# A change to a kernel

A Trainium2 kernel in Tile for eight cores. Each change is traced through the code before it is run; then its result is given, and at the end why.

## The inputs

From the reference program:

~~~python
kernel_name = 'mk_macaron_d1_jaxref_r4_5a853a'
_drawn_inputs = setup_float32
def setup_float32(seed: int=0):
    np.random.seed(seed)
    _w = jnp.asarray
    def _L0_attn_setup():
        import jax, jax.numpy as jnp
        import numpy as np
        B, S, D, H = (2, 512, 256, 16)
        HD = D // H
        key = jax.random.key(0)
        ks = jax.random.split(key, 5)
        return {'x': jax.random.normal(ks[0], (B, S, D), dtype=jnp.float32), 'qkv_w': jax.random.normal(ks[1], (3 * D, D), dtype=jnp.float32) * (1.0 / np.sqrt(D)), 'qkv_b': jax.random.normal(ks[2], (3 * D,), dtype=jnp.float32) * 0.02, 'proj_w': jax.random.normal(ks[3], (D, D), dtype=jnp.float32) * (1.0 / np.sqrt(D)), 'proj_b': jax.random.normal(ks[4], (D,), dtype=jnp.float32) * 0.02}
    _L0_attn_in = _L0_attn_setup()
    def _L0_ffn_setup():
        import jax, jax.numpy as jnp
        import numpy as np
        TOP_K = 4
        CAP_FACTOR = 4
        def swiglu(x, w1, w2, w3):
            return jax.nn.silu(x @ w1) * (x @ w3) @ w2
        key = jax.random.key(0)
        ks = jax.random.split(key, 8)
        B, S, D, H, E = (2, 512, 256, 128, 32)
        Hs = 2 * H
        sd = lambda *sh: 1.0 / np.sqrt(sh[-2])
        x = jax.random.normal(ks[0], (B, S, D), dtype=jnp.float32)
        Wg = jax.random.normal(ks[1], (D, E), dtype=jnp.float32) * (1.0 / np.sqrt(D))
        W1 = jax.random.normal(ks[2], (E, D, H), dtype=jnp.float32) * (1.0 / np.sqrt(D))
        W3 = jax.random.normal(ks[3], (E, D, H), dtype=jnp.float32) * (1.0 / np.sqrt(D))
        W2 = jax.random.normal(ks[4], (E, H, D), dtype=jnp.float32) * (1.0 / np.sqrt(H))
        Ws1 = jax.random.normal(ks[5], (D, Hs), dtype=jnp.float32) * (1.0 / np.sqrt(D))
        Ws3 = jax.random.normal(ks[6], (D, Hs), dtype=jnp.float32) * (1.0 / np.sqrt(D))
        Ws2 = jax.random.normal(ks[7], (Hs, D), dtype=jnp.float32) * (1.0 / np.sqrt(Hs))
        return {'x': x, 'Wg': Wg, 'W1': W1, 'W2': W2, 'W3': W3, 'Ws1': Ws1, 'Ws2': Ws2, 'Ws3': Ws3}
    _L0_ffn_in = _L0_ffn_setup()
    _d = {'L0_attn_x': _L0_attn_in['x'], 'L0_attn_qkv_w': _L0_attn_in['qkv_w'], 'L0_attn_qkv_b': _L0_attn_in['qkv_b'], 'L0_attn_proj_w': _L0_attn_in['proj_w'], 'L0_attn_proj_b': _L0_attn_in['proj_b'], 'L0_ffn_Wg': _L0_ffn_in['Wg'], 'L0_ffn_W1': _L0_ffn_in['W1'], 'L0_ffn_W2': _L0_ffn_in['W2'], 'L0_ffn_W3': _L0_ffn_in['W3'], 'L0_ffn_Ws1': _L0_ffn_in['Ws1'], 'L0_ffn_Ws2': _L0_ffn_in['Ws2'], 'L0_ffn_Ws3': _L0_ffn_in['Ws3']}
    _x0 = _d['L0_attn_x']
    _d['L0_attn_x'] = jax.random.normal(jax.random.fold_in(jax.random.key(0), 1), (1, 4096, 256), dtype=_x0.dtype)
    del _x0
    return _d
def setup_float32(seed=0):
    import zlib
    import numpy as np
    out = dict(_drawn_inputs(seed))
    spreads = {}
    factors = {'L0_attn_proj_b': 3.162}
    for name, (base, spread) in spreads.items():
        noise = np.random.default_rng([zlib.crc32(name.encode()), seed]).standard_normal(out[name].shape)
        drawn = base * np.exp(spread * noise) if base else spread * noise
        out[name] = jnp.asarray(drawn.astype(out[name].dtype))
    for name, factor in factors.items():
        out[name] = (out[name] * factor).astype(out[name].dtype)
    return out
def setup_inputs():
    return {k: jnp.asarray(v).astype(jnp.bfloat16) for k, v in setup_float32(0).items()}
~~~

## The kernel

This version passes the check below. Parts that the changes do not touch are left out, as marked.

~~~python
import math
import concourse.bass as bass
import concourse.tile as tile
from concourse import mybir
from concourse.kernels.custom_comms.mesh import (
    tile_mesh_allgather_device,
    tile_mesh_alltoall_device,
)
F32 = mybir.dt.float32
BF16 = mybir.dt.bfloat16
ACTF = mybir.ActivationFunctionType
ALU = mybir.AluOpType
AX = mybir.AxisListType
GROUPS = [list(range(8))]
P = 128
NT = 4
D = 256
E = 32
NS = 32
CAP = 2048.0
EPS = 1e-5
LOG2E = 1.4426950408889634
YS = 128.0 * LOG2E * 0.25
SH = 35
YB = (127.0 - SH) * 128.0
LN3 = math.log(3.003) - SH * math.log(2.0)
MOE_SLOW = 0
ATT_SLOW = 0
I16 = mybir.dt.int16
I32 = mybir.dt.int32
def input_shard_spec():
    return {"L0_attn_x": (None, ("core_a", "core_b", "hbm"), None)}
def kernel(tc, ins, outs):
    nc = tc.nc
    out = outs[0]
    pid = nc.sync.partition_id()
    with (
        tc.sbuf_pool(name="const", bufs=1) as cp,
        tc.sbuf_pool(name="work", bufs=1) as wp,
    ):
        K = Kern(tc, nc, ins, out, pid, cp, wp)
        K.run()
class Kern:
    def __init__(self, tc, nc, ins, out, pid, cp, wp):
        self.tc, self.nc, self.ins, self.out, self.pid, self.cp, self.wp = tc, nc, ins, out, pid, cp, wp
    def consts(self):
        nc, cp = self.nc, self.cp
        ones = cp.tile([P, P], BF16, name="ones")
        nc.vector.memset(ones[:], 1.0)
        ident = cp.tile([P, P], BF16, name="ident")
        nc.gpsimd.affine_select(out=ident[:], in_=ones[:], pattern=[[-1, P]], compare_op=ALU.is_equal,
                                fill=0.0, base=0, channel_multiplier=1)
        tri = cp.tile([P, P], BF16, name="tri")
        nc.gpsimd.affine_select(out=tri[:], in_=ones[:], pattern=[[1, P]], compare_op=ALU.is_gt,
                                fill=0.0, base=0, channel_multiplier=-1)
        iota = cp.tile([P, NS, E], BF16, name="iota")
        nc.gpsimd.iota(iota[:], pattern=[[1, NS], [0, E]], base=1, channel_multiplier=0,
                       allow_small_or_imprecise_dtypes=True)
        self.ones, self.ident, self.tri, self.iota = ones, ident, tri, iota
        lts = cp.tile([P, 8, 8], F32, name="lts")
# ... lines 61 to 63 left out
        lt = cp.tile([P, 8], F32, name="lt")
        nc.sync.dma_start(out=lt[:], in_=lts[:].rearrange("p c r -> p (c r)")[:, bass.ds(self.pid * 8, 8)])
        self.lt = lt
        epst = cp.tile([P, 1], F32, name="epst")
        nc.vector.memset(epst[:], EPS)
        self.epst = epst
    def loads(self):
        nc, cp, ins = self.nc, self.cp, self.ins
        x = cp.tile([P, NT, D], BF16, name="x")
        nc.sync.dma_start(out=x[:], in_=ins["L0_attn_x"][0, :, :].rearrange("(t p) d -> p t d", p=P))
        wg = cp.tile([P, 2, E], BF16, name="wg")
        nc.scalar.dma_start(out=wg[:], in_=ins["L0_ffn_Wg"][:, :].rearrange("(p h) e -> p h e", h=2))
        self.x, self.wg = x, wg
        w1 = cp.tile([P, E, 2, P], BF16, name="w1")
        w3 = cp.tile([P, E, 2, P], BF16, name="w3")
        w2 = cp.tile([P, E, D], BF16, name="w2")
        ws1 = cp.tile([P, 2, D], BF16, name="ws1")
        ws3 = cp.tile([P, 2, D], BF16, name="ws3")
        ws2 = cp.tile([P, 2, D], BF16, name="ws2")
        self.w1, self.w2, self.w3, self.ws1, self.ws2, self.ws3 = w1, w2, w3, ws1, ws2, ws3
# ... lines 84 to 86 left out
        wr = cp.tile([96, D], BF16, name="wr")
        br = cp.tile([64, 1], BF16, name="br")
        bvr = cp.tile([1, 32], BF16, name="bvr")
# ... lines 90 to 95 left out
        pw = cp.tile([P, 2, D], BF16, name="pw")
        nc.sync.dma_start(out=pw[:], in_=ins["L0_attn_proj_w"][:, :].rearrange("(h p) d -> p h d", h=2))
        pb = cp.tile([1, D], BF16, name="pb")
        nc.sync.dma_start(out=pb[:], in_=ins["L0_attn_proj_b"][:].unsqueeze(0))
        self.wr, self.br, self.bvr, self.pw, self.pb = wr, br, bvr, pw, pb
        G = 4
        for g in range(0, E, G):
            nc.sync.dma_start(out=w1[:, g:g + G], in_=ins["L0_ffn_W1"][g:g + G].rearrange("e (p h) f -> p e h f", h=2))
            nc.sync.dma_start(out=w3[:, g:g + G], in_=ins["L0_ffn_W3"][g:g + G].rearrange("e (p h) f -> p e h f", h=2))
        nc.sync.dma_start(out=ws2[:], in_=ins["L0_ffn_Ws2"][:, :].rearrange("(h p) f -> p h f", h=2))
        for g in range(0, E, 2 * G):
            nc.sync.dma_start(out=w2[:, g:g + 2 * G], in_=ins["L0_ffn_W2"][g:g + 2 * G].rearrange("e p d -> p e d"))
    def layernorm(self, xin, name):
        nc, wp = self.nc, self.wp
        xn = wp.tile([P, NT, D], BF16, name="xn_" + name, tag="xn")
        st = wp.tile([P, NT, 6], F32, name="st_" + name, tag="st")
        mv = wp.tile([P, NT, 2], F32, name="mv_" + name, tag="mv")
        rs = wp.tile([P, NT], F32, name="rs_" + name, tag="rs")
        for t in range(NT):
            nc.vector.bn_stats(st[:, t, :], xin[:, t, :])
            nc.vector.bn_aggr(mv[:, t, :], st[:, t, :])
        nc.scalar.activation(rs[:], mv[:, :, 1], ACTF.Sqrt, bias=self.epst[:])
        nc.vector.reciprocal(rs[:], rs[:])
        for t in range(NT):
            nc.vector.tensor_scalar(xn[:, t, :], xin[:, t, :], mv[:, t, 0:1], rs[:, t:t + 1], ALU.subtract, ALU.mult)
        return xn
    def moe(self, xres, L, mid, shared, fin, send, after):
        nc, tc, wp = self.nc, self.tc, self.wp
        xn = self.layernorm(xres, "moe%d" % L)
        with (
            tc.psum_pool(name="mps%d" % L, bufs=6) as pp,
            tc.psum_pool(name="mpy%d" % L, bufs=2) as py,
            tc.sbuf_pool(name="msb%d" % L, bufs=1) as sp,
            tc.sbuf_pool(name="msr%d" % L, bufs=3) as sr,
        ):
            xnT = sp.tile([P, 2, NT * P], BF16, name="xnT")
            for h in range(2):
                pt = pp.tile([P, NT * P], BF16, name="pt", tag="mm")
# ... lines 134 to 139 left out
            lg = pp.tile([P, NT, E], F32, name="lg", tag="mm")
            for t in range(NT):
                for h in range(2):
                    nc.tensor.matmul(lg[:, t, :], lhsT=xnT[:, h, t * P:(t + 1) * P], rhs=self.wg[:, h, :],
                                     start=(h == 0), stop=(h == 1))
            top = sp.tile([P, NT, 8], F32, name="top")
            for t in range(NT):
                nc.vector.max(top[:, t, :], lg[:, t, :])
            mask = sp.tile([P, NT, E], BF16, name="mask")
            nc.vector.tensor_tensor(mask[:], lg[:], top[:, :, 3:4].to_broadcast([P, NT, E]), ALU.is_ge)
            ex = sp.tile([P, NT, E], F32, name="ex")
            nc.vector.tensor_tensor(ex[:], lg[:], top[:, :, 0:1].to_broadcast([P, NT, E]), ALU.subtract)
            nc.scalar.activation(ex[:], ex[:], ACTF.Exp)
            sm = sp.tile([P, NT], F32, name="sm")
            nc.vector.tensor_reduce(sm[:], ex[:], AX.X, ALU.add)
            nc.vector.reciprocal(sm[:], sm[:])
            pos = pp.tile([P, NT * E], F32, name="pos", tag="mm")
            nc.tensor.matmul(pos[:], lhsT=self.tri[:], rhs=mask[:].rearrange("p t e -> p (t e)"), start=True, stop=True)
            pos3 = pos[:].rearrange("p (t e) -> p t e", t=NT)
            cn = pp.tile([P, NT, E], F32, name="cn", tag="mm")
            nc.tensor.matmul(cn[:].rearrange("p t e -> p (t e)"), lhsT=self.ones[:], rhs=mask[:].rearrange("p t e -> p (t e)"),
                             start=True, stop=True)
            p1 = sp.tile([P, NT, E], BF16, name="p1")
            nc.vector.scalar_tensor_tensor(p1[:], pos3, 1.0, mask[:], ALU.add, ALU.mult)
            oh = sp.tile([P, NT, NS, E], BF16, name="oh")
            for t in range(NT):
                nc.vector.tensor_tensor(oh[:, t], p1[:, t:t + 1, :].to_broadcast([P, NS, E]), self.iota[:], ALU.is_equal)
            w = sp.tile([P, NT, E], F32, name="w")
            nc.vector.tensor_tensor(w[:], ex[:], mask[:], ALU.mult)
            wb = sp.tile([P, NT, E], BF16, name="wb")
            nc.vector.tensor_tensor(wb[:], w[:], sm[:].unsqueeze(2).to_broadcast([P, NT, E]), ALU.mult)
            ohw = sp.tile([P, NT, E, NS], BF16, name="ohw")
            for t in range(NT):
                nc.gpsimd.tensor_tensor(ohw[:, t], oh[:, t].rearrange("p s e -> p e s"),
                                        wb[:, t, :].unsqueeze(2).to_broadcast([P, E, NS]), ALU.mult)
            xg = sp.tile([P, 2, E, NT, NS], BF16, name="xg")
            k = 0
            for t in range(NT):
                for h in range(2):
                    for q in range(2):
                        pg = pp.tile([P, 16, E], F32, name="pg", tag="mm")
                        nc.tensor.matmul(pg[:], lhsT=xn[:, t, h::2], rhs=oh[:, t, 16 * q:16 * q + 16, :], start=True, stop=True)
                        dst = xg[:, h, :, t, 16 * q:16 * q + 16].rearrange("p e s -> p s e")
                        if k % 2 == 0:
                            nc.scalar.copy(dst, pg[:])
                        else:
                            nc.vector.tensor_copy(dst, pg[:])
                        k += 1
            cns = sp.tile([P, NT, E], F32, name="cns")
            nc.scalar.copy(cns[:], cn[:])
            own = sp.tile([P, E], F32, name="own")
            nc.gpsimd.tensor_tensor(own[:], cns[:, 0], cns[:, 1], ALU.add)
            nc.gpsimd.tensor_tensor(own[:], own[:], cns[:, 2], ALU.add)
            nc.gpsimd.tensor_tensor(own[:], own[:], cns[:, 3], ALU.add)
            call = sp.tile([P, 8, E], F32, name="call")
            tile_mesh_allgather_device(tc, call[:], own[:], "R p f -> S p R f", replica_groups=GROUPS)
            hs = sp.tile([P, 2, NT * P], BF16, name="hs")
            for f in range(2):
                p1s = pp.tile([P, NT * P], F32, name="p1s", tag="mm")
                p3s = pp.tile([P, NT * P], F32, name="p3s", tag="mm")
                for h in range(2):
                    nc.tensor.matmul(p1s[:], lhsT=self.ws1[:, h, f * P:(f + 1) * P], rhs=xnT[:, h, :], start=(h == 0), stop=(h == 1))
                for h in range(2):
                    nc.tensor.matmul(p3s[:], lhsT=self.ws3[:, h, f * P:(f + 1) * P], rhs=xnT[:, h, :], start=(h == 0), stop=(h == 1))
                sl = sr.tile([P, NT * P], BF16, name="sl", tag="sl")
                nc.scalar.activation(sl[:], p1s[:], ACTF.Silu)
                nc.vector.tensor_tensor(hs[:, f, :], sl[:], p3s[:], ALU.mult)
            hg = sp.tile([P, E, NT, NS], BF16, name="hg")
            for g in range(0, E, 4):
                p1g = pp.tile([P, 4, P], F32, name="p1g", tag="mm")
                p3g = pp.tile([P, 4, P], F32, name="p3g", tag="mm")
# ... lines 211 to 215 left out
                sl = sr.tile([P, NT * P], BF16, name="sl", tag="sl")
                nc.scalar.activation(sl[:], p1g[:].rearrange("p a b -> p (a b)"), ACTF.Silu)
                nc.vector.tensor_tensor(hg[:, g:g + 4].rearrange("p e t s -> p (e t s)"), sl[:],
                                        p3g[:].rearrange("p a b -> p (a b)"), ALU.mult)
            if L == 0:
                xr = sp.tile([P, NT, D], F32, name="xr")
# ... lines 222 to 226 left out
            ohT = sp.tile([P, NT, 8, P], BF16, name="ohT")
            ET = mybir.EngineType
            obs, ys = {}, {}
            def down(t):
                for q in range(2):
                    po = pp.tile([P, 4, P], BF16, name="po", tag="mm")
                    for g in range(4):
                        e0 = 4 * (4 * q + g)
                        nc.tensor.transpose(po[:, g, :], ohw[:, t, e0:e0 + 4, :].rearrange("p e s -> p (e s)"), self.ident[:])
                    if q == 0:
                        nc.vector.tensor_copy(ohT[:, t, 4 * q:4 * q + 4, :], po[:])
                    else:
                        nc.scalar.copy(ohT[:, t, 4 * q:4 * q + 4, :], po[:])
                obs[t] = sr.tile([P, 8, D], BF16, name="ob", tag="ob")
                for g0 in range(0, 8, 2):
                    pd = pp.tile([P, 2, D], F32, name="pd", tag="mm")
                    for g2 in range(2):
                        for j in range(4):
                            nc.tensor.matmul(pd[32 * j:32 * j + 32, g2, :], lhsT=hg[:, 4 * (g0 + g2) + j, t, :],
                                             rhs=self.w2[:, 4 * (g0 + g2) + j, :], start=True, stop=True,
                                             skip_group_check=True, tile_position=(0, 32 * j))
                    if g0 == 2 or (g0 == 6 and L == 1):
                        nc.vector.tensor_copy(obs[t][:, g0:g0 + 2, :], pd[:])
                    else:
                        nc.scalar.copy(obs[t][:, g0:g0 + 2, :], pd[:])
            def scatter(t):
                y = py.tile([P, D], F32, name="y", tag="y")
                for f in range(2):
                    nc.tensor.matmul(y[:], lhsT=hs[:, f, t * P:(t + 1) * P], rhs=self.ws2[:, f, :], start=(f == 0), stop=False)
                for g in range(8):
                    nc.tensor.matmul(y[:], lhsT=ohT[:, t, g, :], rhs=obs[t][:, g, :], start=False, stop=(g == 7))
                fin(t, y, xr)
            with (
                tc.collective(replica_groups=GROUPS, shared_outs=[x[:] for x in shared], sems=NT) as cc,
                tc.manual_schedule(engines={ET.PE, ET.Activation, ET.DVE, ET.Pool}),
            ):
                def bcast(t):
                    own = send(t, pp)
                    inc = cc.remote_dma_broadcast_einops(shared[t][:], own, remote_sem=cc.sems[t], repeat="R p f -> S p R f")
                    return inc
                def wait(t, inc):
                    cc.wait_inc(cc.sems[t], inc, acquire=[shared[t][:]])
                    after(t, pp)
                down(0)
                down(1)
                scatter(0)
                down(2)
                i0 = bcast(0)
                scatter(1)
                down(3)
                i1 = bcast(1)
                scatter(2)
                wait(0, i0)
                i2 = bcast(2)
                scatter(3)
                wait(1, i1)
                i3 = bcast(3)
                wait(2, i2)
                wait(3, i3)
    def moe_dense_if(self, sp, pp, py, sr, xr, ohw, xnT, p1, wb, cns, call):
        nc, tc = self.nc, self.tc
        ET = mybir.EngineType
        tot = sp.tile([P, E], F32, name="tot")
        nc.vector.tensor_reduce(tot[:], call[:].rearrange("p r e -> p e r"), AX.X, ALU.add)
        mx = sp.tile([P, 2], F32, name="mx")
        nc.vector.tensor_reduce(mx[:, 0:1], cns[:].rearrange("p t e -> p (t e)"), AX.X, ALU.max)
        nc.vector.tensor_reduce(mx[:, 1:2], tot[:], AX.X, ALU.max)
        nc.vector.tensor_scalar(mx[:, 0:1], mx[:, 0:1], float(NS), None, ALU.is_gt)
        nc.vector.tensor_scalar(mx[:, 1:2], mx[:, 1:2], CAP, None, ALU.is_gt)
        over = sp.tile([P, 1], I32, name="over")
        nc.vector.tensor_tensor(over[:], mx[:, 0:1], mx[:, 1:2], ALU.add)
        v = nc.values_load(over[0:1, 0:1], min_val=0, max_val=2)
        with tc.If(v > MOE_SLOW):
            bp = sp.tile([P, E], F32, name="bp")
            bt = sp.tile([P, E, 8], F32, name="bt")
            nc.vector.tensor_tensor(bt[:], call[:].rearrange("p r e -> p e r"), self.lt[:].unsqueeze(1).to_broadcast([P, E, 8]), ALU.mult)
            nc.vector.tensor_reduce(bp[:], bt[:], AX.X, ALU.add)
            wk = sp.tile([P, NT, E], F32, name="wk")
            for t in range(NT):
                nc.vector.tensor_tensor(wk[:, t], p1[:, t], bp[:], ALU.add)
                nc.vector.tensor_scalar(wk[:, t], wk[:, t], CAP, None, ALU.is_le)
                nc.vector.tensor_tensor(wk[:, t], wk[:, t], wb[:, t], ALU.mult)
                if t + 1 < NT:
                    nc.vector.tensor_tensor(bp[:], bp[:], cns[:, t], ALU.add)
            nc.vector.tensor_scalar(wk[:], wk[:], 0.5, None, ALU.mult)
            nc.vector.memset(ohw[:], 0.0)
            with tc.For_i(0, E, 1) as e:
                es = bass.ds(e, 1)
                ph = [pp.tile([P, NT * P], F32, name="ph%d" % i, tag="mm") for i in range(2)]
                for i, wt in enumerate((self.w1, self.w3)):
                    for h in range(2):
                        nc.tensor.matmul(ph[i][:], lhsT=wt[:].rearrange("p e h f -> p (e h) f")[:, bass.ds(e * 2 + h, 1), :].squeeze(1),
                                         rhs=xnT[:, h, :], start=(h == 0), stop=(h == 1))
                sl = sr.tile([P, NT * P], BF16, name="sl", tag="sl")
                nc.scalar.activation(sl[:], ph[0][:], ACTF.Silu)
                hd = sr.tile([P, NT * P], BF16, name="hd", tag="sl")
                nc.vector.tensor_tensor(hd[:], sl[:], ph[1][:], ALU.mult)
                for t in range(NT):
                    y = py.tile([P, D], F32, name="y", tag="y")
                    nc.tensor.matmul(y[:], lhsT=hd[:, t * P:(t + 1) * P], rhs=self.w2[:, es, :].squeeze(1), start=True, stop=True)
                    nc.vector.scalar_tensor_tensor(xr[:, t], y[:], wk[:, t, es], xr[:, t], ALU.mult, ALU.add)
    def attn_consts(self):
        nc, cp = self.nc, self.cp
        oc = self.ones
        sel = cp.tile([64, 2, 4, 32], BF16, name="sel")
        nc.gpsimd.memset(sel[:], 0.0)
        nc.gpsimd.affine_select(out=sel[:, 0], in_=oc[0:64].rearrange("p (a b) -> p a b", a=4), pattern=[[0, 4], [-1, 32]],
                                compare_op=ALU.is_equal, fill=0.0, base=0, channel_multiplier=1)
        nc.gpsimd.affine_select(out=sel[:, 1, 0::2, :], in_=oc[0:64, 0:64].rearrange("p (a b) -> p a b", a=2),
                                pattern=[[0, 2], [-1, 32]], compare_op=ALU.is_equal, fill=0.0, base=-32, channel_multiplier=1)
        red = cp.tile([P, 64], BF16, name="red")
        tmp = cp.tile([P, 4, 32], BF16, name="redt")
        nc.gpsimd.affine_select(out=tmp[:], in_=oc[:].rearrange("p (a b) -> p a b", a=4), pattern=[[-32, 4], [-1, 32]],
                                compare_op=ALU.is_equal, fill=0.0, base=0, channel_multiplier=1)
        nc.gpsimd.memset(red[:], 0.0)
        nc.gpsimd.tensor_tensor(tmp[:, 0:2], tmp[:, 0:2], tmp[:, 2:4], ALU.add)
        for hd in range(2):
            nc.gpsimd.tensor_tensor(red[64 * hd:64 * hd + 64, 32 * hd:32 * hd + 32], tmp[64 * hd:64 * hd + 64, 0],
                                    tmp[64 * hd:64 * hd + 64, 1], ALU.add)
        m8 = cp.tile([P, 2, 4], F32, name="m8")
        nc.gpsimd.memset(m8[:], 1.0)
        for base, mul in ((0, 1), (15, -1)):
            nc.gpsimd.affine_select(out=m8[:], in_=m8[:], pattern=[[-16 * mul, 2], [-32 * mul, 4]], compare_op=ALU.is_ge,
                                    fill=0.0, base=base, channel_multiplier=mul)
        hm = cp.tile([P, 2], F32, name="hm")
        nc.gpsimd.tensor_tensor(m8[:, :, 0:2], m8[:, :, 0:2], m8[:, :, 2:4], ALU.add)
        nc.gpsimd.tensor_tensor(hm[:], m8[:, :, 0], m8[:, :, 1], ALU.add)
        self.sel, self.red, self.hm = sel, red, hm
    def attn_prep(self, pp):
        nc, cp, sel = self.nc, self.cp, self.sel
        self.wT = cp.tile([P, 2, 2, P], BF16, name="wT")
        self.wvT = cp.tile([P, 2, 32], BF16, name="wvT")
        self.kb = cp.tile([P, 1], F32, name="kb")
        self.qs = cp.tile([P, 2], F32, name="qs")
        self.qb = cp.tile([P, 2], F32, name="qb")
        self.vb = cp.tile([P, 32], F32, name="vb")
        self.pT = cp.tile([P, 2, D], BF16, name="pT")
        for m in range(2):
            pw = pp.tile([P, 2, P], F32, name="pw", tag="mm")
            for h in range(2):
                nc.tensor.matmul(pw[:, h, :], lhsT=self.wr[0:64, h * P:(h + 1) * P], rhs=sel[:, m].rearrange("p a b -> p (a b)"),
                                 start=True, stop=True)
            nc.scalar.copy(self.wT[:, m], pw[:])
        pbq = pp.tile([P, 64], F32, name="pbq", tag="mm")
        for m in range(2):
            nc.tensor.matmul(pbq[:, m:m + 1], lhsT=sel[:, m].rearrange("p a b -> p (a b)"), rhs=self.br[:], start=True, stop=True)
        nc.tensor.matmul(pbq[:, 32:64], lhsT=self.ones[0:1, :], rhs=self.bvr[:], start=True, stop=True)
        nc.vector.tensor_scalar(self.qs[:], self.hm[:], YS, None, ALU.mult)
        nc.vector.tensor_scalar(self.qb[:], self.qs[:], pbq[:, 0:1], None, ALU.mult)
        nc.vector.tensor_copy(self.kb[:], pbq[:, 1:2])
        nc.vector.tensor_copy(self.vb[:], pbq[:, 32:64])
        pv = pp.tile([P, 2, 32], BF16, name="pv", tag="mm")
# ... lines 379 to 381 left out
        pp_ = pp.tile([P, 2, D], BF16, name="pp_", tag="mm")
# ... lines 383 to 386 left out
    def attn_tiles(self, sp):
        nc = self.nc
        self.k4 = sp.tile([P, 16, P], BF16, name="k4")
        self.va = sp.tile([P, 32, 2, 32], BF16, name="va")
        nc.gpsimd.memset(self.va[:], 0.0)
        nc.gpsimd.memset(self.va[:, :, :, 16:17], 1.0)
        self.v2 = sp.tile([P, 32, 2, 32], BF16, name="v2")
        self.qall = sp.tile([P, 2, 8, 512], BF16, name="qall")
    def ln_tile(self, x, out, wp):
        nc = self.nc
        st = wp.tile([P, 6], F32, name="lst", tag="lst")
        mv = wp.tile([P, 2], F32, name="lmv", tag="lmv")
        rs = wp.tile([P, 1], F32, name="lrs", tag="lrs")
        nc.vector.bn_stats(st[:], x)
        nc.vector.bn_aggr(mv[:], st[:])
        nc.scalar.activation(rs[:], mv[:, 1:2], ACTF.Sqrt, bias=self.epst[:])
        nc.vector.reciprocal(rs[:], rs[:])
        nc.vector.tensor_scalar(out, x, mv[:, 0:1], rs[:], ALU.subtract, ALU.mult)
    def moe0_hooks(self, jp, x1, xall):
        nc = self.nc
        xns = {}
        def fin(t, y, xr):
            nc.vector.scalar_tensor_tensor(x1[:, t, :], y[:], 0.5, xr[:, t, :], ALU.mult, ALU.add)
            xns[t] = jp.tile([P, D], BF16, name="xn2", tag="xn2_%d" % (t % 2))
            self.ln_tile(x1[:, t, :], xns[t][:], jp)
        def send(t, pp):
            pt = pp.tile([P, 2, P], BF16, name="ptx", tag="mm")
            for h in range(2):
                nc.tensor.transpose(pt[:, h], xns[t][:, h * P:(h + 1) * P], self.ident[:])
            own = jp.tile([P, 2 * P], BF16, name="own%d" % t)
            nc.vector.tensor_copy(own[:], pt[:].rearrange("p h n -> p (h n)"))
            return own[:]
        return fin, send, lambda t, pp: self.project(t, pp, xall)
    def project(self, t, pp, xall):
        nc = self.nc
        xv = [xall[i][:].rearrange("p r (h n) -> p r h n", h=2) for i in range(NT)]
        x4 = xv[t]
        for r0 in (0, 4):
            if t % 2 == 1:
                pk = pp.tile([P, 4, P], F32, name="pk", tag="mm")
                for h in range(2):
                    for g in range(2):
                        nc.tensor.matmul(pk[64 * g:64 * g + 64], lhsT=self.wT[:, 1, h, 64 * g:64 * g + 64],
                                         rhs=xv[t - 1 + g][:, r0:r0 + 4, h, :], start=(h == 0), stop=(h == 1),
                                         skip_group_check=True, tile_position=(0, 64 * g))
                dst = self.k4[:].rearrange("p (r a) n -> p r a n", a=2)[:, r0:r0 + 4, t // 2, :]
                nc.vector.tensor_scalar(dst, pk[:], self.kb[:], None, ALU.add)
            pq = pp.tile([P, 4, P], F32, name="pq", tag="mm")
            for h in range(2):
                nc.tensor.matmul(pq[:], lhsT=self.wT[:, 0, h, :], rhs=x4[:, r0:r0 + 4, h, :], start=(h == 0), stop=(h == 1))
            nc.scalar.activation(self.qall[:, 0, r0:r0 + 4, t * P:(t + 1) * P], pq[:], ACTF.Identity, bias=self.qb[:, 0:1],
                                 scale=self.qs[:, 0:1])
            nc.vector.tensor_scalar(self.qall[:, 1, r0:r0 + 4, t * P:(t + 1) * P], pq[:], self.qs[:, 1:2], self.qb[:, 1:2],
                                    ALU.mult, ALU.add)
        pv = pp.tile([P, 8, 32], F32, name="pvx", tag="mm")
        for r in range(8):
            for h in range(2):
                nc.tensor.matmul(pv[:, r, :], lhsT=x4[:, r, h, :], rhs=self.wvT[:, h, :], start=(h == 0), stop=(h == 1),
                                 skip_group_check=True)
        dst = self.va[:].rearrange("p (r t) a b -> p r t a b", t=NT)[:, :, t, :, 0:16]
        nc.vector.tensor_tensor(dst, pv[:].rearrange("p r (a b) -> p r a b", a=2),
                                self.vb[:].rearrange("p (a b) -> p a b", a=2).unsqueeze(1).to_broadcast([P, 8, 2, 16]), ALU.add)
        nc.vector.tensor_scalar(self.v2[:].rearrange("p (r t) a b -> p r t (a b)", t=NT)[:, :, t],
                                self.va[:].rearrange("p (r t) a b -> p r t (a b)", t=NT)[:, :, t], 2.0, None, ALU.mult)
    def attention(self, sp, x1):
        nc, tc, wp = self.nc, self.tc, self.wp
        qall, k4, va, v2 = self.qall, self.k4, self.va, self.v2
        osend = sp.tile([P, 8, NT * 32], BF16, name="osend")
        rcs = sp.tile([P, 8, NT, 2], F32, name="rcs")
        self.attn_loop(qall, k4, va, v2, osend, rcs)
        self.attn_safe_if(sp, qall, k4, va, osend, rcs)
        oall = sp.tile([P, 8, NT * 32], BF16, name="oall")
        tile_mesh_alltoall_device(tc, oall[:], osend[:], replica_groups=GROUPS)
        x2 = wp.tile([P, NT, D], F32, name="x2")
        o4 = oall[:].rearrange("p r (t f) -> p r t f", t=NT)
        with tc.psum_pool(name="ops", bufs=2) as pp:
            oT = sp.tile([P, NT, 2, P], BF16, name="oT")
            oc = sp.tile([P, NT, 8, 32], BF16, name="oc")
            for t in range(NT):
                nc.vector.tensor_copy(oc[:, t], o4[:, :, t, :])
                pt = pp.tile([P, 2, P], BF16, name="pt", tag="o")
                for h in range(2):
                    nc.tensor.transpose(pt[:, h, :], oc[:, t, 4 * h:4 * h + 4, :].rearrange("p r f -> p (r f)"), self.ident[:])
                nc.scalar.copy(oT[:, t], pt[:])
                py = pp.tile([P, D], F32, name="py", tag="py")
                for h in range(2):
                    nc.tensor.matmul(py[:], lhsT=oT[:, t, h, :], rhs=self.pT[:, h, :], start=(h == 0), stop=False)
                nc.tensor.matmul(py[:], lhsT=self.ones[0:1, :], rhs=self.pb[:], start=False, stop=True)
                nc.vector.tensor_tensor(x2[:, t, :], py[:], x1[:, t, :], ALU.add)
        return x2
    def attn_loop(self, qall, k4, va, v2, osend, rcs):
        nc, tc = self.nc, self.tc
        esc = 1.0 / (128.0 * LOG2E)
        ET = mybir.EngineType
        DC, ZB, LAG = 320, 4, 8
        AC = 1024 - DC
        NP = 128
        with (
            tc.psum_pool(name="sps", bufs=1) as ps,
            tc.psum_pool(name="ops2", bufs=1) as po,
            tc.sbuf_pool(name="pex", bufs=20) as pe,
# ... lines 488 to 491 left out
        ):
            S = [ps.tile([P, 2, 512], F32, name="s%d" % k) for k in range(3)]
# ... lines 494 to 496 left out
            def slot():
                k = state["slot"]
                state["slot"] = (k + 1) % 3
                return k
            def scores(n):
                c, b, hd = n // 32, n % 32 // 2, n % 2
                k = slot()
                for m in range(4):
                    for r in range(2):
                        nc.tensor.matmul(S[k][32 * m:32 * m + 32, r, :], lhsT=k4[64 * r:64 * r + 64, b, 32 * m:32 * m + 32],
                                         rhs=qall[64 * r:64 * r + 64, hd, c, :], start=True, stop=True, skip_group_check=True,
                                         tile_position=(64 * r, 32 * m))
                return k
            def exps(n, k):
                e = pe.tile([P, AC], BF16, name="e", tag="e")
                nc.scalar.activation(e[:], flat[k][:, 0:AC], ACTF.Exp, bias=LN3, scale=esc)
                et[n] = e
                m = n // ZB
                if m not in zt:
                    zt[m] = pw3.tile([P, ZB, DC], I16, name="z", tag="z")
                nc.vector.tensor_scalar(zt[m][:, n % ZB, :], flat[k][:, AC:1024], YB, 0.0, ALU.add, ALU.max)
            def terms(m, step):
                if m < 0 or m not in zt:
                    return
                if step == 0:
                    w = pw3.tile([P, ZB, DC], I16, name="w", tag="w")
                    nc.vector.tensor_scalar(w[:], zt[m][:], 0x7F, 0x3F80, ALU.bitwise_and, ALU.bitwise_or)
                    dt[m] = [w]
                elif step == 1:
                    ee = pz.tile([P, ZB, DC], I16, name="ee", tag="ee")
                    nc.vector.tensor_scalar(ee[:], zt[m][:], 0x7F80, None, ALU.bitwise_and)
                    zw = pz.tile([P, ZB, DC], BF16, name="zw", tag="zw")
# ... lines 529 to 533 left out
            def pv_pair(p, us=(0, 1, 2, 3)):
                c, b = p // 16, p % 16
                if c not in ot:
                    ot[c] = po.tile([P, 2, 512], F32, name="o", tag="o")
                QA = AC - 512
# ... lines 539 to 559 left out
            def reduce(c, o):
                k = slot()
                for t in range(NT):
                    for r in range(2):
                        nc.tensor.matmul(S[k][:, 0, 64 * t:64 * t + 64], lhsT=o[:, r, t * P:(t + 1) * P], rhs=self.red[:],
                                         start=(r == 0), stop=(r == 1), skip_group_check=True)
                pf = S[k][:, 0, 0:256].rearrange("p (t h f) -> p t h f", t=NT, h=2)
                rc = rcs[:, c]
                nc.vector.reciprocal(rc, pf[:, :, :, 16])
                nc.vector.tensor_tensor(osend[:, c, :].rearrange("p (t h f) -> p t h f", t=NT, h=2), pf[:, :, :, 0:16],
                                        rc.unsqueeze(3).to_broadcast([P, NT, 2, 16]), ALU.mult)
# ... lines 571 to 578 left out
            for q in range(NP + LAG + 2):
# ... lines 580 to 592 left out
                for c in ends:
                    if c is not None:
                        o = os_.tile([P, 2, 512], BF16, name="ob", tag="ob")
# ... lines 596 to 600 left out
    def attn_safe_if(self, sp, qall, k4, va, osend, rcs):
        nc, tc = self.nc, self.tc
        ET = mybir.EngineType
        esc = 1.0 / (128.0 * LOG2E)
        ok = sp.tile([P, 64], F32, name="ok")
        okb = sp.tile([P, 64], BF16, name="okb")
# ... lines 607 to 609 left out
        bad = sp.tile([P, 1], I32, name="bad")
        badf = sp.tile([P, 1], F32, name="badf")
        with tc.psum_pool(name="gps", bufs=1) as gp:
            pb = gp.tile([P, 64], F32, name="pb")
# ... lines 614 to 619 left out
        with tc.If(v > ATT_SLOW):
# ... lines 621 to 624 left out
            ):
                qt = fs.tile([P, 2, P], BF16, name="qt", tag="qt")
                nc.vector.tensor_copy(qt[:], qf[:, :, bass.ds(i * P, P)])
                for hd in range(2):
                    def score(out, g, r):
                        nc.tensor.matmul(out, lhsT=qt[64 * r:64 * r + 64, hd, :],
                                         rhs=k4[64 * r:64 * r + 64, 4 * g:4 * g + 4, :].rearrange("p i n -> p (i n)"),
                                         start=True, stop=True, tile_position=(64 * r, 0))
                    mx = fs.tile([P, 8], F32, name="mx", tag="mx")
                    for g in range(4):
                        for r in range(2):
                            s1 = fp.tile([P, 512], F32, name="s1", tag="s")
                            score(s1[:], g, r)
                            nc.vector.tensor_reduce(mx[:, 2 * g + r:2 * g + r + 1], s1[:], AX.X, ALU.max)
                    nb = fs.tile([P, 1], F32, name="nb", tag="nb")
                    nc.vector.tensor_reduce(nb[:], mx[:], AX.X, ALU.max)
                    nc.vector.tensor_scalar(nb[:], nb[:], -esc, None, ALU.mult)
                    o = fp.tile([P, 32], F32, name="o", tag="o")
                    for g in range(4):
                        for r in range(2):
                            s1 = fp.tile([P, 512], F32, name="s1", tag="s")
                            score(s1[:], g, r)
                            pr = fs.tile([P, 512], BF16, name="pr", tag="pr")
                            nc.scalar.activation(pr[:], s1[:], ACTF.Exp, bias=nb[:], scale=esc)
                            pt = fp.tile([P, 4, P], BF16, name="pt", tag="t")
                            for k in range(4):
                                nc.tensor.transpose(pt[:, k], pr[:, k * P:(k + 1) * P], self.ident[:])
                            ps = fs.tile([P, 4, P], BF16, name="ps", tag="ps")
                            nc.vector.tensor_copy(ps[:], pt[:])
                            for k in range(4):
                                nc.tensor.matmul(o[:], lhsT=ps[:, k], rhs=va[:, 2 * (4 * g + k) + r, hd, :],
                                                 start=(g == 0 and r == 0 and k == 0), stop=(g == 3 and r == 1 and k == 3))
                    rc = fs.tile([P, 1], F32, name="rc", tag="rc")
                    nc.vector.reciprocal(rc[:], o[:, 16:17])
                    nc.vector.tensor_scalar(of[:, bass.ds(i, 1), 16 * hd:16 * hd + 16].squeeze(1), o[:, 0:16], rc[:], None, ALU.mult)
    def moe1_hooks(self, jp, oall):
        nc = self.nc
        dst = self.out[0, :, :].rearrange("(r t p) d -> p r t d", r=8, t=NT)
        obs = {}
        def fin(t, y, xr):
            obs[t] = jp.tile([P, D], BF16, name="outb%d" % t)
            nc.vector.scalar_tensor_tensor(obs[t][:], y[:], 0.5, xr[:, t, :], ALU.mult, ALU.add)
        def after(t, pp):
            nc.sync.dma_start(out=dst[:, :, t], in_=oall[t][:])
        return fin, lambda t, pp: obs[t][:], after
    def run(self):
        tc = self.tc
        self.consts()
        self.loads()
        self.attn_consts()
        with tc.sbuf_pool(name="asb", bufs=1) as sp:
            self.attn_tiles(sp)
            x1 = self.wp.tile([P, NT, D], F32, name="x1")
            with tc.sbuf_pool(name="prj", bufs=1) as jp:
                xall = [jp.tile([P, 8, 2 * P], BF16, name="xall%d" % t) for t in range(NT)]
                self.moe(self.x, 0, self.attn_prep, xall, *self.moe0_hooks(jp, x1, xall))
            x2 = self.attention(sp, x1)
        with tc.sbuf_pool(name="fin", bufs=1) as jp:
            oall = [jp.tile([P, 8, D], BF16, name="outall%d" % t) for t in range(NT)]
            self.moe(x2, 1, lambda pp: None, oall, *self.moe1_hooks(jp, oall))
~~~

## The check

Each version is built for the chip and then run in the instruction-level simulator with its race detector on. The run must end, and the outputs must be finite and agree with the reference within bounds. A version can fail by a data race, a semaphore race, a deadlock, NaN or inf, wrong values, a read of memory that it has not written, or a refusal by the build. The simulator fills memory that was never written with NaN and refuses most reads of bytes that still belong to an earlier tile. Tile gives a tile its slot at its first write; tiles of one tag take their slots in the order in which the code first writes them, while other ready work may be reordered; a deadlock over slots is found when the kernel is built.

## Change 1, to the kernel above

~~~diff
--- before.py
+++ after.py
@@ -105,6 +105,9 @@
         nc.sync.dma_start(out=ws2[:], in_=ins["L0_ffn_Ws2"][:, :].rearrange("(h p) f -> p h f", h=2))
         for g in range(0, E, 2 * G):
             nc.sync.dma_start(out=w2[:, g:g + 2 * G], in_=ins["L0_ffn_W2"][g:g + 2 * G].rearrange("e p d -> p e d"))
+    def preload(self, func, after):
+        junk = self.wp.tile([P, 1], F32, name="junk", tag="junk")
+        self.nc.scalar.activation(junk[:], after, func)
     def layernorm(self, xin, name):
         nc, wp = self.nc, self.wp
         xn = wp.tile([P, NT, D], BF16, name="xn_" + name, tag="xn")
@@ -115,6 +118,7 @@
             nc.vector.bn_stats(st[:, t, :], xin[:, t, :])
             nc.vector.bn_aggr(mv[:, t, :], st[:, t, :])
         nc.scalar.activation(rs[:], mv[:, :, 1], ACTF.Sqrt, bias=self.epst[:])
+        self.preload(ACTF.Exp, rs[:, 0:1])
         nc.vector.reciprocal(rs[:], rs[:])
         for t in range(NT):
             nc.vector.tensor_scalar(xn[:, t, :], xin[:, t, :], mv[:, t, 0:1], rs[:, t:t + 1], ALU.subtract, ALU.mult)
@@ -150,6 +154,7 @@
             ex = sp.tile([P, NT, E], F32, name="ex")
             nc.vector.tensor_tensor(ex[:], lg[:], top[:, :, 0:1].to_broadcast([P, NT, E]), ALU.subtract)
             nc.scalar.activation(ex[:], ex[:], ACTF.Exp)
+            self.preload(ACTF.Silu, ex[:, 0, 0:1])
             sm = sp.tile([P, NT], F32, name="sm")
             nc.vector.tensor_reduce(sm[:], ex[:], AX.X, ALU.add)
             nc.vector.reciprocal(sm[:], sm[:])
@@ -163,7 +168,19 @@
             nc.vector.scalar_tensor_tensor(p1[:], pos3, 1.0, mask[:], ALU.add, ALU.mult)
             oh = sp.tile([P, NT, NS, E], BF16, name="oh")
             for t in range(NT):
-                nc.vector.tensor_tensor(oh[:, t], p1[:, t:t + 1, :].to_broadcast([P, NS, E]), self.iota[:], ALU.is_equal)
+                eng = nc.gpsimd if t == NT - 1 else nc.vector
+                eng.tensor_tensor(oh[:, t], p1[:, t:t + 1, :].to_broadcast([P, NS, E]), self.iota[:], ALU.is_equal)
+            hs = sp.tile([P, 2, NT * P], BF16, name="hs")
+            for f in range(2):
+                p1s = py.tile([P, 512], F32, name="p1s", tag="y")
+                p3s = py.tile([P, 512], F32, name="p3s", tag="y")
+                for h in range(2):
+                    nc.tensor.matmul(p1s[:], lhsT=self.ws1[:, h, f * P:(f + 1) * P], rhs=xnT[:, h, :], start=(h == 0), stop=(h == 1))
+                for h in range(2):
+                    nc.tensor.matmul(p3s[:], lhsT=self.ws3[:, h, f * P:(f + 1) * P], rhs=xnT[:, h, :], start=(h == 0), stop=(h == 1))
+                sl = sr.tile([P, NT * P], BF16, name="sl", tag="sl")
+                nc.scalar.activation(sl[:], p1s[:], ACTF.Silu)
+                nc.vector.tensor_tensor(hs[:, f, :], sl[:], p3s[:], ALU.mult)
             w = sp.tile([P, NT, E], F32, name="w")
             nc.vector.tensor_tensor(w[:], ex[:], mask[:], ALU.mult)
             wb = sp.tile([P, NT, E], BF16, name="wb")
@@ -180,7 +197,7 @@
                         pg = pp.tile([P, 16, E], F32, name="pg", tag="mm")
                         nc.tensor.matmul(pg[:], lhsT=xn[:, t, h::2], rhs=oh[:, t, 16 * q:16 * q + 16, :], start=True, stop=True)
                         dst = xg[:, h, :, t, 16 * q:16 * q + 16].rearrange("p e s -> p s e")
-                        if k % 2 == 0:
+                        if k % 8 in (0, 2, 4, 6, 7):
                             nc.scalar.copy(dst, pg[:])
                         else:
                             nc.vector.tensor_copy(dst, pg[:])
@@ -193,17 +210,6 @@
             nc.gpsimd.tensor_tensor(own[:], own[:], cns[:, 3], ALU.add)
             call = sp.tile([P, 8, E], F32, name="call")
             tile_mesh_allgather_device(tc, call[:], own[:], "R p f -> S p R f", replica_groups=GROUPS)
-            hs = sp.tile([P, 2, NT * P], BF16, name="hs")
-            for f in range(2):
-                p1s = pp.tile([P, NT * P], F32, name="p1s", tag="mm")
-                p3s = pp.tile([P, NT * P], F32, name="p3s", tag="mm")
-                for h in range(2):
-                    nc.tensor.matmul(p1s[:], lhsT=self.ws1[:, h, f * P:(f + 1) * P], rhs=xnT[:, h, :], start=(h == 0), stop=(h == 1))
-                for h in range(2):
-                    nc.tensor.matmul(p3s[:], lhsT=self.ws3[:, h, f * P:(f + 1) * P], rhs=xnT[:, h, :], start=(h == 0), stop=(h == 1))
-                sl = sr.tile([P, NT * P], BF16, name="sl", tag="sl")
-                nc.scalar.activation(sl[:], p1s[:], ACTF.Silu)
-                nc.vector.tensor_tensor(hs[:, f, :], sl[:], p3s[:], ALU.mult)
             hg = sp.tile([P, E, NT, NS], BF16, name="hg")
             for g in range(0, E, 4):
                 p1g = pp.tile([P, 4, P], F32, name="p1g", tag="mm")
@@ -250,12 +256,12 @@
                     else:
                         nc.scalar.copy(obs[t][:, g0:g0 + 2, :], pd[:])
             def scatter(t):
-                y = py.tile([P, D], F32, name="y", tag="y")
+                y = py.tile([P, 512], F32, name="y", tag="y")[:, 0:D]
                 for f in range(2):
                     nc.tensor.matmul(y[:], lhsT=hs[:, f, t * P:(t + 1) * P], rhs=self.ws2[:, f, :], start=(f == 0), stop=False)
                 for g in range(8):
                     nc.tensor.matmul(y[:], lhsT=ohT[:, t, g, :], rhs=obs[t][:, g, :], start=False, stop=(g == 7))
-                fin(t, y, xr)
+                return y
             with (
                 tc.collective(replica_groups=GROUPS, shared_outs=[x[:] for x in shared], sems=NT) as cc,
                 tc.manual_schedule(engines={ET.PE, ET.Activation, ET.DVE, ET.Pool}),
@@ -266,23 +272,31 @@
                     return inc
                 def wait(t, inc):
                     cc.wait_inc(cc.sems[t], inc, acquire=[shared[t][:]])
-                    after(t, pp)
+                    return after(t, pp) or []
+                def run(later):
+                    for f in later:
+                        f()
                 down(0)
                 down(1)
-                scatter(0)
+                y0 = scatter(0)
+                fin(0, y0, xr)
                 down(2)
                 i0 = bcast(0)
-                scatter(1)
+                y1 = scatter(1)
+                fin(1, y1, xr)
                 down(3)
                 i1 = bcast(1)
-                scatter(2)
-                wait(0, i0)
+                y2 = scatter(2)
+                fin(2, y2, xr)
+                y3 = scatter(3)
                 i2 = bcast(2)
-                scatter(3)
-                wait(1, i1)
+                fin(3, y3, xr)
+                l0 = wait(0, i0)
                 i3 = bcast(3)
-                wait(2, i2)
-                wait(3, i3)
+                run(l0)
+                run(wait(1, i1))
+                run(wait(2, i2))
+                run(wait(3, i3))
     def moe_dense_if(self, sp, pp, py, sr, xr, ohw, xnT, p1, wb, cns, call):
         nc, tc = self.nc, self.tc
         ET = mybir.EngineType
@@ -322,7 +336,7 @@
                 hd = sr.tile([P, NT * P], BF16, name="hd", tag="sl")
                 nc.vector.tensor_tensor(hd[:], sl[:], ph[1][:], ALU.mult)
                 for t in range(NT):
-                    y = py.tile([P, D], F32, name="y", tag="y")
+                    y = py.tile([P, 512], F32, name="y", tag="y")[:, 0:D]
                     nc.tensor.matmul(y[:], lhsT=hd[:, t * P:(t + 1) * P], rhs=self.w2[:, es, :].squeeze(1), start=True, stop=True)
                     nc.vector.scalar_tensor_tensor(xr[:, t], y[:], wk[:, t, es], xr[:, t], ALU.mult, ALU.add)
     def attn_consts(self):
@@ -361,6 +375,10 @@
         self.qb = cp.tile([P, 2], F32, name="qb")
         self.vb = cp.tile([P, 32], F32, name="vb")
         self.pT = cp.tile([P, 2, D], BF16, name="pT")
+        self.pbx = cp.tile([P, D], F32, name="pbx")
+        pbt = pp.tile([P, D], F32, name="pbt", tag="mm")
+        nc.tensor.matmul(pbt[:], lhsT=self.ones[0:1, :], rhs=self.pb[:], start=True, stop=True)
+        nc.scalar.copy(self.pbx[:], pbt[:])
         for m in range(2):
             pw = pp.tile([P, 2, P], F32, name="pw", tag="mm")
             for h in range(2):
@@ -406,9 +424,11 @@
         nc = self.nc
         xns = {}
         def fin(t, y, xr):
-            nc.vector.scalar_tensor_tensor(x1[:, t, :], y[:], 0.5, xr[:, t, :], ALU.mult, ALU.add)
+            nc.vector.scalar_tensor_tensor(x1[:, t, :], y, 0.5, xr[:, t, :], ALU.mult, ALU.add)
             xns[t] = jp.tile([P, D], BF16, name="xn2", tag="xn2_%d" % (t % 2))
             self.ln_tile(x1[:, t, :], xns[t][:], jp)
+            if t == NT - 1:
+                self.preload(ACTF.Exp, self.epst[:])
         def send(t, pp):
             pt = pp.tile([P, 2, P], BF16, name="ptx", tag="mm")
             for h in range(2):
@@ -421,6 +441,7 @@
         nc = self.nc
         xv = [xall[i][:].rearrange("p r (h n) -> p r h n", h=2) for i in range(NT)]
         x4 = xv[t]
+        later = []
         for r0 in (0, 4):
             if t % 2 == 1:
                 pk = pp.tile([P, 4, P], F32, name="pk", tag="mm")
@@ -430,27 +451,30 @@
                                          rhs=xv[t - 1 + g][:, r0:r0 + 4, h, :], start=(h == 0), stop=(h == 1),
                                          skip_group_check=True, tile_position=(0, 64 * g))
                 dst = self.k4[:].rearrange("p (r a) n -> p r a n", a=2)[:, r0:r0 + 4, t // 2, :]
-                nc.vector.tensor_scalar(dst, pk[:], self.kb[:], None, ALU.add)
+                nc.scalar.activation(dst, pk[:], ACTF.Identity, bias=self.kb[:])
             pq = pp.tile([P, 4, P], F32, name="pq", tag="mm")
             for h in range(2):
                 nc.tensor.matmul(pq[:], lhsT=self.wT[:, 0, h, :], rhs=x4[:, r0:r0 + 4, h, :], start=(h == 0), stop=(h == 1))
             nc.scalar.activation(self.qall[:, 0, r0:r0 + 4, t * P:(t + 1) * P], pq[:], ACTF.Identity, bias=self.qb[:, 0:1],
                                  scale=self.qs[:, 0:1])
-            nc.vector.tensor_scalar(self.qall[:, 1, r0:r0 + 4, t * P:(t + 1) * P], pq[:], self.qs[:, 1:2], self.qb[:, 1:2],
-                                    ALU.mult, ALU.add)
+            later.append(lambda pq=pq, r0=r0: nc.vector.tensor_scalar(
+                self.qall[:, 1, r0:r0 + 4, t * P:(t + 1) * P], pq[:], self.qs[:, 1:2], self.qb[:, 1:2], ALU.mult, ALU.add))
         pv = pp.tile([P, 8, 32], F32, name="pvx", tag="mm")
         for r in range(8):
             for h in range(2):
                 nc.tensor.matmul(pv[:, r, :], lhsT=x4[:, r, h, :], rhs=self.wvT[:, h, :], start=(h == 0), stop=(h == 1),
                                  skip_group_check=True)
         dst = self.va[:].rearrange("p (r t) a b -> p r t a b", t=NT)[:, :, t, :, 0:16]
-        nc.vector.tensor_tensor(dst, pv[:].rearrange("p r (a b) -> p r a b", a=2),
-                                self.vb[:].rearrange("p (a b) -> p a b", a=2).unsqueeze(1).to_broadcast([P, 8, 2, 16]), ALU.add)
-        nc.vector.tensor_scalar(self.v2[:].rearrange("p (r t) a b -> p r t (a b)", t=NT)[:, :, t],
-                                self.va[:].rearrange("p (r t) a b -> p r t (a b)", t=NT)[:, :, t], 2.0, None, ALU.mult)
+        later.append(lambda: nc.vector.tensor_tensor(
+            dst, pv[:].rearrange("p r (a b) -> p r a b", a=2),
+            self.vb[:].rearrange("p (a b) -> p a b", a=2).unsqueeze(1).to_broadcast([P, 8, 2, 16]), ALU.add))
+        return later
     def attention(self, sp, x1):
         nc, tc, wp = self.nc, self.tc, self.wp
         qall, k4, va, v2 = self.qall, self.k4, self.va, self.v2
+        nc.gpsimd.tensor_scalar(v2[:], va[:], 2.0, 1.0, ALU.mult, ALU.mult)
+        for t in range(NT):
+            nc.gpsimd.tensor_tensor(x1[:, t, :], x1[:, t, :], self.pbx[:], ALU.add)
         osend = sp.tile([P, 8, NT * 32], BF16, name="osend")
         rcs = sp.tile([P, 8, NT, 2], F32, name="rcs")
         self.attn_loop(qall, k4, va, v2, osend, rcs)
@@ -459,7 +483,7 @@
         tile_mesh_alltoall_device(tc, oall[:], osend[:], replica_groups=GROUPS)
         x2 = wp.tile([P, NT, D], F32, name="x2")
         o4 = oall[:].rearrange("p r (t f) -> p r t f", t=NT)
-        with tc.psum_pool(name="ops", bufs=2) as pp:
+        with tc.psum_pool(name="ops", bufs=4) as pp:
             oT = sp.tile([P, NT, 2, P], BF16, name="oT")
             oc = sp.tile([P, NT, 8, 32], BF16, name="oc")
             for t in range(NT):
@@ -470,8 +494,7 @@
                 nc.scalar.copy(oT[:, t], pt[:])
                 py = pp.tile([P, D], F32, name="py", tag="py")
                 for h in range(2):
-                    nc.tensor.matmul(py[:], lhsT=oT[:, t, h, :], rhs=self.pT[:, h, :], start=(h == 0), stop=False)
-                nc.tensor.matmul(py[:], lhsT=self.ones[0:1, :], rhs=self.pb[:], start=False, stop=True)
+                    nc.tensor.matmul(py[:], lhsT=oT[:, t, h, :], rhs=self.pT[:, h, :], start=(h == 0), stop=(h == 1))
                 nc.vector.tensor_tensor(x2[:, t, :], py[:], x1[:, t, :], ALU.add)
         return x2
     def attn_loop(self, qall, k4, va, v2, osend, rcs):
@@ -663,7 +686,7 @@
         obs = {}
         def fin(t, y, xr):
             obs[t] = jp.tile([P, D], BF16, name="outb%d" % t)
-            nc.vector.scalar_tensor_tensor(obs[t][:], y[:], 0.5, xr[:, t, :], ALU.mult, ALU.add)
+            nc.vector.scalar_tensor_tensor(obs[t][:], y, 0.5, xr[:, t, :], ALU.mult, ALU.add)
         def after(t, pp):
             nc.sync.dma_start(out=dst[:, :, t], in_=oall[t][:])
         return fin, lambda t, pp: obs[t][:], after
~~~

### Trace

1. Diff, in order.
- `preload`: new [P,1] F32 tile `junk` in `wp` (bufs=1), written by ScalarE.
- `layernorm`: Exp preload reading `rs[:, 0:1]`.
- `moe`: Silu preload reading `ex[:, 0, 0:1]`; `oh[:, 3]` moves to GpSimd; the `hs` block moves up, with `p1s`/`p3s` under `py` tag "y" at [P,512]; the engine split of the `xg` copies changes.
- `scatter` returns `y`, a [:, 0:D] slice of a 512-wide tile; the `fin`, `bcast` and `wait` order changes; `run` executes deferred closures. `moe_dense_if` gets the same `y` shape.
- `attn_prep`: `pbx` [P,D] F32, from PSUM tile `pbt` (tag "mm").
- Hooks: `fin` takes `y` without `[:]`; Exp preload at t=3.
- `project`: `pk` evacuated by ScalarE; `qall[:, 1]` and `va` writes deferred; `v2` writes removed.
- `attention`: GpSimd writes `v2` whole and adds `pbx` to `x1`; pool "ops" goes to 4; the bias matmul is dropped.

2. Preload. Could `junk` be read unwritten, or produce inf? It is only written. Inputs are `rs`, a standard deviation after `ACTF.Sqrt` with `bias=self.epst[:]`, then `ex`, which is at most 1 after the subtraction of the top value, then `epst` = 1e-5. Exp and Silu of these are finite for the normalised-scale data. The in-place `reciprocal(rs[:], rs[:])` is a write after the preload's read, and Tile orders it. Reuse of the one `junk` slot has only ScalarE writers, with no later reader holding it.

3. `oh[:, 3]` on GpSimd. Operands are `p1`, `self.iota` and `oh`, all SBUF, so the no-PSUM rule for GpSimd in the Trainium skill's PSUM page is met. `is_equal` through `tensor_tensor` on that engine: the Trainium skill does not say that it is refused or allowed. The next GpSimd reader is `ohw[:, t]` with the same partition on input and output, so each core reads what it wrote; Tile adds the waits anyway. The PE reader `rhs=oh[:, t, ...]` is a tracked cross-engine read.

4. Moved `hs`. Its sources are `xnT`, read already by the `lg` matmuls above, and `ws1`/`ws3`, allocated in `loads` (their loads are in left-out lines, and the old block read them under these names too). Slots of tag "y", two: f=0 takes p1s slot 0, p3s slot 1. f=1 p1s needs slot 0, freed by the Silu; p3s needs slot 1, freed by the multiply into `hs`. Neither release depends on f=1. Each tile is 512×4 = 2048 bytes, one bank; 6 + 2 = 8 banks, as before. `sl` has 3 slots.

5. The "mm" rotation before the experts: `cn` stays live until `nc.scalar.copy(cns[:], cn[:])` after 16 `pg` tiles. Removing four `p1s`/`p3s` tiles only relieves this tag. The copies with k % 8 in (0,2,4,6,7) go to ScalarE, the rest to VectorE: every k writes its `dst` once.

6. Manual-schedule order and slots of "y". y0 slot 0, `fin(0)`; y1 slot 1, `fin(1)`; y2 needs slot 0, whose last reader `fin(0)` is earlier; y2's `fin(2)` follows at once; y3 needs slot 1, freed by `fin(1)`. No wait points forward. `y` as a slice: `y[:]` on it gives the same 256 columns, and `fin` reads [P,256] against `xr[:, t, :]`.

7. Other tiles in that order. `xn2_0`: xns[0] is read in `bcast(0)`, before `fin(2)` rewrites the slot. `xn2_1`: xns[1] is read in `bcast(1)`, before `fin(3)`. `bcast(2)` comes after `fin(2)` and `bcast(3)` after `fin(3)`, so `send` finds its entry. For "ob" with 3 slots, `down(3)` needs obs[0]'s slot, whose reader `scatter(0)` precedes it. `scatter(3)` has obs[3] and ohT[3] from `down(3)`.

8. Cross-core cycle? `wait(0, i0)` now stands before `bcast(3)` and after broadcasts 0 to 2 of each core. It needs only every core's broadcast 0. Waits 1, 2, 3 follow all four broadcasts. No core needs a peer's event that the peer issues after a wait on it. Each t keeps its own `cc.sems[t]` and one `inc`, so no count is shared.

9. Deferred closures and "mm" slots. `project(0)` holds pq, pq, pvx (3); `bcast(3)` adds ptx (4); then `run(l0)` frees three. `project(1)`: pk, pq, pk, pq, pvx, at most 5 tiles, all written before its closures run. As a strict rotation with pq0a at slot 0: ptx 3, pk 4, pq 5, pk 0, pq 1, pvx 2; slots 0 to 2 were released by `run(l0)`, emitted earlier. `project(2)` takes 3, 4, 5, whose readers (ptx copy, pk on ScalarE, pq in the `run` of t=1) are earlier. `project(3)` takes 0 to 4, likewise freed by then.

10. Do the closures bind the right values? The first uses `pq=pq, r0=r0` defaults. The second uses `dst` and `pv`, final in that call; `dst` was last assigned to the `va` view, after the loop. `t` belongs to the call. `after(t, pp) or []` passes this list for L=0 and `[]` for L=1, where `after` returns None. All four lists are run: l0 and three inline.

11. PSUM collisions: `pq` is read by ScalarE and later VectorE. The bank tracker serialises a same-bank pair of engines within a tensor, and the deferred read comes later in order. `pk` on ScalarE with `bias=self.kb[:]`, an F32 [P,1], computes the same sum.

12. `v2`. Previously every `[:, :, t]` slice was 2·va over all 32 columns, including the ones in column 16. The new line doubles all of `va` [P,32,2,32], after the last `va` write. Values agree; `attn_loop`'s reads are partly left out but come after this write in the code.

13. Projection bias. `pbx` = ones-row × `pb`: K=1, [128,256] F32, 1 KiB in one bank, copied by ScalarE. `attn_prep` is passed as `mid`, whose call is in left-out lines, and the old `self.pT` also came from it. `x1` gets `pbx` once per t after the MoE ended, and its remaining printed reader is `x2 = py + x1`. The matmul now closes with `stop=(h == 1)`. So the bias is counted exactly once.

14. Pool "ops": tags "o" and "py" at 4 slots each make 8 banks. The printed pools of `moe`, `attn_loop` and the safe branch are scoped and closed by then, so 8 of 8 fit. SBUF grows by about 1 KiB plus a small tile.

15. Weighing: no fault was established. The riskiest new access is the deferred VectorE read of `pq` and `pvx` across `bcast(3)`; `run(l0)` before `run(wait(1, i1))` closes it with six slots. The residual doubt is `is_equal` on GpSimd and the left-out lines. The forecast is that the version passes.

Verdict before the run: it passes the check (chance of passing: 84 in 100).

### Result

The version was refused by the build.

~~~text
AssertionError: tensor_tensor on nc.gpsimd: is_equal with in0 dt.bfloat16, in1 dt.bfloat16 and out dt.bfloat16 has no Pool-engine datapath: with a floating-point out the Pool engine runs only pow, or add, subtract and mult on floating-point inputs (neuron-cc: NCC_IBIR766 "the Pool engine only supports pow/add/subtract/mult for float TensorTensor", or NCC_IXCG966 / NCC_IXCG083 when in0 is a 32- or 64-bit integer); use nc.vector.tensor_tensor
~~~

## Trying a fix

The message refuses a `tensor_tensor` on `nc.gpsimd` with `is_equal`, all three operands bfloat16: with a floating-point output Pool runs only pow, add, subtract and mult. The change's line `eng = nc.gpsimd if t == NT - 1 else nc.vector` sends the comparison for t = 3 there; `p1`, `self.iota` and `oh` are all BF16 tiles. Step 3 of the trace left this support as a doubt and did not settle it. One repair here is an engine that compares these two float tensors elementwise with `tensor_tensor`. VectorE already does so for t = 0 to 2, so the fourth goes back to it, and only this line's move is undone. The other printed `tensor_tensor` calls on `nc.gpsimd`, the new `x1` plus `pbx` included, use add or mult on floating-point tiles. The `is_equal` uses in `consts` and `attn_consts` are `affine_select`, which the passing version had.

~~~diff
--- before.py
+++ after.py
@@ -169,6 +169,5 @@
             oh = sp.tile([P, NT, NS, E], BF16, name="oh")
             for t in range(NT):
-                eng = nc.gpsimd if t == NT - 1 else nc.vector
-                eng.tensor_tensor(oh[:, t], p1[:, t:t + 1, :].to_broadcast([P, NS, E]), self.iota[:], ALU.is_equal)
+                nc.vector.tensor_tensor(oh[:, t], p1[:, t:t + 1, :].to_broadcast([P, NS, E]), self.iota[:], ALU.is_equal)
             hs = sp.tile([P, 2, NT * P], BF16, name="hs")
             for f in range(2):
~~~

All four comparisons become the form that the passing version built, so this message cannot recur. The patch adds no tile, slot or cross-engine order. The remaining risk is a second fault that the early refusal hid: the GpSimd `tensor_scalar` on `v2`, the eight banks of pool "ops", or the six "mm" slots under the deferred closures. The operations are multiplications and the counts fit on the printed code, so a pass is the likelier result. Chance of passing: 85 in 100.

The patched version passed the check.

The run confirms that the refusal came from the GpSimd comparison and that no second fault shows in the check; the patched version was not run on a chip. The patch cures the fault: the illegal instruction is gone, and no order is added. It gives up the offload of the comparison for t = 3 to GpSimd and keeps the rest of the change, whose hunks no run tested one by one.

## Why change 1 failed

The rule that decides the case comes from the message: it ties what GpSimd may run in a `tensor_tensor` to the ALU operation and the dtypes, and a comparison with a floating-point output is outside that set. The message names only the engine, the operation and the dtypes, so no schedule or data value takes part; the first such instruction in the printed code is in the first `moe` call, L = 0. Before the change every trip of the `oh` loop stood on `nc.vector`, which protected these lines.

On a chip. The build refuses this version, so no program exists and nothing reaches a chip.

The trace in hindsight. Step 3 went wrong. It named the operands and the operation, checked that all of them lie in SBUF, left open whether GpSimd runs `is_equal` through `tensor_tensor`, and moved on. Step 15 kept this as residual doubt but ranked the deferred `pq` and `pvx` reads as riskier and forecast a pass. The printed code gave a warning: every printed GpSimd `tensor_tensor` of the kernel before the change is `ALU.mult` or `ALU.add`, while the `tensor_tensor` comparisons `is_ge` and `is_equal` stand on `nc.vector`. That pattern suggests the rule without proving it.

Step 9 stands: `project(2)` creates pq, pq, pvx, three tiles, and `project(3)` five, so the slots named, 3 to 5 and then 0 to 4, agree with a strict rotation over six. The patched version passed with the deferred closures unchanged.

To carry over. When a change moves a `tensor_tensor` to GpSimd, check the ALU operation together with the input and output dtypes, not only the operands' memory: by this message a floating-point output there allows pow, or add, subtract and mult on floating-point inputs, and a comparison such as `is_equal` is refused.
